# A change to a kernel

A Trainium2 kernel in raw Bass. Each change is traced through the code before it is run; then its result is given, and at the end why.

## The kernel

This version passes the check below. Parts that the changes do not touch are left out, as marked.

~~~python
from contextlib import ExitStack
import concourse.bass as bass
from concourse import mybir
F32 = mybir.dt.float32
BF16 = mybir.dt.bfloat16
I32 = mybir.dt.int32
ALU = mybir.AluOpType
ACT = mybir.ActivationFunctionType
AX = mybir.AxisListType
P = 128
STEPS = 4
CH = 4
# ... lines 13 to 15 left out
J1 = 25
# ... lines 17 to 28 left out
    def __init__(self, engine, sem, base=0):
        self.engine, self.sem, self.base, self.n = engine, sem, base, 0
# ... lines 31 to 34 left out
def pairs(engine, total, body):
    with engine.Fori(0, total // 2) as i:
        body(i * 2, 0, i)
        body(i * 2 + 1, 1, i)
    if total % 2:
        body(total - 1, 0, total // 2)
def pairs_after_first(engine, total, body):
    body(0, 0, 0, True)
    if total > 2:
        with engine.Fori(0, (total - 1) // 2) as i:
            body(i * 2 + 1, 1, i, False)
            body(i * 2 + 2, 0, i + 1, False)
    if total % 2 == 0:
        body(total - 1, 1, total // 2 - 1, False)
def gnn_program(nc, x, src, dst, attr, weight, w_bond, b_bond, w_ih, w_hh, b_ih, b_hh, out):
    N, D = x.shape
    E = src.shape[0]
    KA = attr.shape[1]
    assert D == 32 and KA == 16 and E % (P * J1) == 0
    HB = up(N, P) // P
# ... lines 55 to 57 left out
    IT1 = T1 // J1
# ... lines 59 to 67 left out
    NT = J3 * CPT
    NGR = IT3 // GI
    GW = GI * NT
    assert T3 * P < BIG and T2 * P < BIG and HB <= P and HB * D <= 7 * 512 and NT == P and T2 % 4 == 0
    r3 = nc.dram_tensor("edges_by_node", [T3 * P, W3], F32).ap()
    m2 = nc.dram_tensor("messages_by_bucket", [T2 * P, D + 1], F32).ap()
    st = nc.dram_tensor("chunk_sums", [NCH, D], F32).ap()
    ht = nc.dram_tensor("h_table", [HG * P, D], F32).ap()
# ... lines 76 to 81 stand in the diff
            return outer.enter_context(nc.semaphore(name))
        def alloc(stack):
            def sb(name, shape, dt=F32):
                return stack.enter_context(nc.sbuf_tensor(name, shape, dt))
            def pb(name, shape, dt=F32):
                return stack.enter_context(nc.psum_tensor(name, shape, dt))
            return sb, pb
        sb, _ = alloc(outer)
        iota_b = sb("iota_b", [P, P], BF16)
        iota1_b = sb("iota1_b", [P, P], BF16)
        iota1_f = sb("iota1_f", [P, P])
        part_f = sb("part_f", [P, 1])
        ident_f = sb("ident_f", [P, P])
        ident_b = sb("ident_b", [P, P], BF16)
        after_b = sb("after_b", [P, P], BF16)
        rest_b = sb("rest_b", [P, P], BF16)
        before_f = sb("before_f", [P, P])
        before_b = sb("before_b", [P, P], BF16)
        ones_f = sb("ones_f", [P, P])
        minus2 = sb("minus2", [P, 1])
        ones_b = sb("ones_b", [P, P], BF16)
# ... lines 103 to 113 left out
        def hold(engine):
            engine.sem_inc(s_seen, 1)
# ... lines 116 to 120 left out
        with ExitStack() as sort:
            sb, pb = alloc(sort)
            lo_s = sb("lo_s", [P, IT1 + 1, J1], BF16)
            hi_s = sb("hi_s", [P, IT1 + 1, J1], BF16)
            lo_d = sb("lo_d", [P, IT1 + 1, J1], BF16)
            hi_d = sb("hi_d", [P, IT1 + 1, J1], BF16)
            groups = [(a, a + JG) for a in range(0, J1, JG)]
            def onehots(eng, out, key, width):
                n = out.shape[1]
                return eng.tensor_tensor(out, iota_b[:, 0:width].unsqueeze(1).broadcast_to([P, n, width]),
                                         key.unsqueeze(2).broadcast_to([P, n, width]), ALU.is_equal)
# ... lines 132 to 137 stand in the diff
            s_zero = sem("zeros_made")
            s_fill = sem("tables_cleared")
            s_oh_v = sem("onehots_by_vector")
            s_oh_a = sem("onehots_by_scalar")
# ... lines 142 to 144 left out
            with ExitStack() as c1:
                sb, pb = alloc(c1)
                oh_s = [sb(f"oh_s{b}", [P, J1, P], BF16) for b in range(2)]
                oh_hs = [sb(f"oh_hs{b}", [P, J1, HB], BF16) for b in range(2)]
                oh_hd = [sb(f"oh_hd{b}", [P, J1, HB], BF16) for b in range(2)]
                oh_d = [sb(f"oh_d{b}", [P, J1, P], BF16) for b in range(2)]
                dist = sb("distance", [P, J1, P], BF16)
                key_v = [sb(f"key_v{b}", [P, 3, J1], BF16) for b in range(2)]
# ... lines 153 to 158 stand in the diff
                iota_i = sb("iota_i", [P, P], I32)
                part_i = sb("part_i", [P, 1], I32)
                pnode_s = pb("pnode_s", [P, P])
                pnode_d = pb("pnode_d", [P, P])
                block = c1.enter_context(nc.Block())
                @block.sync
                def _(sp):
# ... lines 166 to 171 stand in the diff
                        flat = table.rearrange("(p a) w -> p (a w)", p=P)
                        for at in range(0, flat.shape[1], 3200):
                            m = min(3200, flat.shape[1] - at)
                            sp.dma_start(flat[:, at:at + m], zeros[:, 0:m]).then_inc(s_fill, 16)
# ... lines 176 to 181 stand in the diff
                    pool.iota(part_i[:], [[1, 1]], base=0, channel_multiplier=1).then_inc(s_iota, 1)
                    pool.memset(zeros[:], 0.0).then_inc(s_iota, 1)
                    pool.memset(one_fill[:], 1.0).then_inc(s_iota, 1)
                    pool.wait_ge(s_iota, 4)
                    pool.sem_inc(s_zero, 1)
                @block.vector
                def _(dve):
# ... lines 189 to 191 left out
                    ch(dve.tensor_copy(iota_b[:], iota_i[:]))
                    ch(dve.tensor_copy(part_f[:], part_i[:]))
                    ch(dve.tensor_scalar(iota1_f[:], iota_f[:], 1.0, None, ALU.add))
                    ch(dve.tensor_scalar(ident_f[:], iota_f[:], part_f[:, 0:1], None, ALU.is_equal))
                    ch(dve.tensor_copy(ident_b[:], ident_f[:]))
                    ch(dve.tensor_scalar(before_f[:], iota_f[:], part_f[:, 0:1], None, ALU.is_gt))
                    ch(dve.tensor_copy(before_b[:], before_f[:]))
                    ch(dve.tensor_scalar(after_b[:], iota_f[:], part_f[:, 0:1], None, ALU.is_lt))
                    ch(dve.tensor_scalar(rest_b[:], iota_f[:], part_f[:, 0:1], None, ALU.is_le))
                    ch(dve.memset(ones_f[:], 1.0))
                    ch(dve.memset(minus2[:], -2.0))
                    ch(dve.memset(zrow[:], 0.0))
                    ch(dve.memset(oh_s[1][:, 0, :], 0.0))
                    dve.sem_inc(s_const, 1)
                    for keys in (lo_s, hi_s, lo_d, hi_d):
                        ch(dve.memset(keys[:, IT1], 0.0))
                    for n, (hi, lo) in enumerate(((hi_s, lo_s), (hi_d, lo_d))):
                        dve.wait_ge(s_keys, 16 * (n + 1))
                        ch(dve.tensor_scalar(tmp_i[:], key_i[:], 7, None, ALU.logical_shift_right))
# ... lines 211 to 216 stand in the diff
                        dve.wait_ge(s_cnt, it + 1)
                        st_ = Chain(dve, s_cv, it * 3 + base)
                        for k, key in enumerate((lo_s, hi_s, hi_d)):
                            st_(dve.tensor_copy(key_v[b][:, k, :], of(key, it)))
                        onehots(dve, oh_s[b][:], key_v[b][:, 0, :], P)
                        onehots(dve, oh_hs[b][:], key_v[b][:, 1, :], HB)
                        onehots(dve, oh_hd[b][:], key_v[b][:, 2, :], HB).then_inc(s_oh_v, 1)
                    pairs(dve, IT1, build)
                    ch.n += 3 * IT1
                    dve.wait_ge(s_cnt, IT1 + 2)
# ... lines 227 to 230 left out
                def _(act):
                    act.wait_ge(s_split, 2)
                    def build(it, b, i):
                        act.wait_ge(s_cnt, it + 1)
                        act.mul(neg[b][:], of(lo_d, it), -1.0).then_inc(s_neg, 1)
                        act.wait_ge(s_neg, it + 1)
                        act.wait_ge(s_oh_a, it)
                        for u in range(J1):
                            last = act.activation(dist[:, u, :], iota_b[:], ACT.Abs, bias=neg[b][:, u:u + 1], scale=1.0)
                        last.then_inc(s_dist, 1)
                        act.wait_ge(s_dist, it + 1)
                        act.activation(oh_d[b][:], dist[:], ACT.Relu, bias=ones_f[:, 0:1], scale=-1.0).then_inc(s_oh_a, 1)
                    pairs(act, IT1, build)
                @block.tensor
                def _(pe):
# ... lines 246 to 249 left out
                    def count(it, b, i):
                        pe.wait_ge(s_oh_v, it + 1)
                        pe.wait_ge(s_oh_a, it + 1)
                        for u in range(J1):
                            pe.matmul(pnode_s[:, 0:HB], oh_s[b][:, u, :], oh_hs[b][:, u, :], start=False, stop=False, skip_group_check=True)
                            last = pe.matmul(pnode_d[:, 0:HB], oh_d[b][:, u, :], oh_hd[b][:, u, :], start=False, stop=False, skip_group_check=True)
                        last.then_inc(s_cnt, 1)
# ... lines 257 to 263 left out
            with ExitStack() as c2:
                sb, pb = alloc(c2)
# ... lines 266 to 272 left out
                first = sb("first_chunk", [P, HB])
                colsum = sb("colsum", [P, HB])
                t1 = sb("plan_tmp", [P, HB])
                ps = pb("plan_psum", [P, 512])
# ... lines 277 to 284 left out
                def _(dve):
                    ch = Chain(dve, s_cv, steps_v[0])
                    one = ones_f[:, 0:1].broadcast_to([P, HB])
                    def product(*job):
                        jobs.append(job)
                        dve.sem_inc(s_pv, 1)
# ... lines 291 to 342 left out
                def _(pe):
                    for n, job in enumerate(jobs):
                        pe.wait_ge(s_pv, n + 1)
                        if job[0] == "transpose":
                            pe.transpose(job[1], job[2], ident_f[:]).then_inc(s_pp, 1)
# ... lines 348 to 392 stand in the diff
                place = [sb(f"place{b}", [P, J1], I32) for b in range(2)]
                slot = sb("slot", [P, J1])
# ... lines 395 to 493 stand in the diff
                        act.copy(row[b][:, :, W_WEIGHT], wt[b][:])
                        act.copy(row[b][:, :, W_DST].bitcast(I32), di[b][:])
                        act.add(row[b][:, :, W_LO_D], of(lo_d, it), 1.0).then_inc(s_row, 1)
                    pairs(act, IT1, body)
# ... lines 498 to 529 stand in the diff
                        for q in (2, 3):
                            ch(dve.scalar_tensor_tensor(out=quarter[:], in0=slot[:], scalar=float(q * QS), in1=quarter[:],
                                                        op0=ALU.is_ge, op1=ALU.add))
                        ch(dve.scalar_tensor_tensor(out=si[:], in0=quarter[:], scalar=-float(QS), in1=slot[:],
                                                    op0=ALU.mult, op1=ALU.add))
# ... lines 535 to 545 left out
                    def place_m2_a(ch, b):
                        ch(dve.tensor_copy(si[:], bpos[b][:]))
# ... lines 548 to 551 left out
                        ch(dve.tensor_tensor(ti[:], ti[:], pos, ALU.bitwise_or))
                        ch(dve.tensor_scalar(si[:], si[:], 7 + L2, 7 + L2, ALU.logical_shift_right, ALU.logical_shift_left))
                        dve.tensor_tensor(pos, si[:], ti[:], ALU.bitwise_or).then_inc(s_place, 1)
# ... lines 555 to 592 stand in the diff
                    ch = Chain(dve, s_v3, last * KP + base)
                    for n in range(len(stages)):
                        place_stage(n, ch, last, last % 2, last // 2)
                @block.gpsimd
                def _(pool):
                    for h in range(HB):
                        pool.indirect_dma_start(
                            out=flags, out_offset=bass.IndirectOffsetOnAxis(ap=flag_at[:, h:h + 1], axis=0),
# ... lines 601 to 610 left out
                    pool.wait_ge(s_sc[0], 16 * J1 * ((IT1 + 1) // 2))
                    pool.wait_ge(s_sc[1], 16 * J1 * (IT1 // 2))
                    pool.wait_ge(s_flag, 16 * HB)
        lay = ExitStack()
        with lay:
# ... lines 616 to 631 left out
            def norm_relu(dve, ch, xin, xout, tmp):
# ... lines 633 to 638 left out
                dve.sem_inc(s_sq, 1)
# ... lines 640 to 646 left out
            with ExitStack() as c6:
                sb, pb = alloc(c6)
# ... lines 649 to 683 left out
                def _(dve):
                    ch = Chain(dve, s_cv, steps_v[0])
                    ch(dve.memset(xs[:, FULL:HG, :], 0.0)) if FULL < HG else None
                    dve.sem_inc(s_xz, 1)
                    ch(dve.memset(wx[:], 0.0))
                    dve.sem_inc(s_wz, 1)
# ... lines 690 to 697 left out
                    dve.sem_inc(s_xz, 1)
# ... lines 699 to 735 left out
            GPB = 2
            NB = J3 // GPB
            RING = 4
            KC = K1 * CPT
            with ExitStack() as c7:
                sb, pb = alloc(c7)
# ... lines 742 to 773 left out
                def _(sp):
                    def step(s):
                        def group(n0, ng, b, i, g, past):
                            for j in range(GI):
                                sp.wait_ge(s_a, n0 + j + 1)
                                sp.wait_ge(s_hb, n0 + j + 1)
                                sp.dma_start(rec[j][:], rows3[bass.ds(g * GI + j, 1)].rearrange("a p w -> (a p) w")).then_inc(s_rec[j], 16)
                            sp.wait_ge(s_scan, ng + 1)
                            sp.dma_start(fl[b][:], flag_rows[bass.ds(g, 1)].rearrange("a q c -> (a q) c")
                                         .unsqueeze(1).broadcast_to([NQ, QP, GW])).then_inc(s_fl[b], 16)
# ... lines 784 to 786 left out
                        for q in range(NQ - 1):
                            sp.dma_start(cr[:, q, :], st[QC * (q + 1) - 1:QC * (q + 1), :].broadcast_to([P, D])).then_inc(s_cr, 16)
# ... lines 789 to 796 left out
                def _(pool):
                    def step(s):
# ... lines 799 to 817 left out
                        for g in range(NG):
                            for h in range(g * GB, (g + 1) * GB):
                                pool.indirect_dma_start(
                                    out=sums[:, h, :], out_offset=None, in_=st,
                                    in_offset=bass.IndirectOffsetOnAxis(ap=last_chunk[:, h:h + 1], axis=0)).then_inc(s_g[g], 16)
                    nsteps(pool, step)
                @block.vector
                def _(dve):
# ... lines 826 to 833 left out
                    dve.sem_inc(s_a, GI)
                    dve.sem_inc(s_hb, GI)
                    dve.sem_inc(s_scan, 2)
                    def step(s):
                        def make_a(n, ng, j, b):
                            dve.wait_ge(s_rec[j], ng * 16 + 16)
                            dve.wait_ge(s_t, n * NB + NB)
                            dve.tensor_tensor(am[b][:], rec[j][:, :, 0:K1].unsqueeze(3).broadcast_to([P, J3, K1, CPT]),
                                              mask_ps.unsqueeze(1).unsqueeze(1).broadcast_to([P, J3, K1, CPT]),
                                              ALU.mult).then_inc(s_a, 1)
                        def scan(ng, b, uses):
# ... lines 845 to 848 left out
                            dve.tensor_tensor_scan(sc[b][:], fl[b][:], pm[:, 0:GW],
                                                   sc[1 - b][:, GW - 1:GW], ALU.mult, ALU.add).then_inc(s_scan, 1)
# ... lines 851 to 872 left out
                        def aggregate(g):
# ... lines 874 to 877 left out
                            for q in range(NQ - 1):
                                ch(dve.tensor_tensor(crt[:], cr[:, q, :].unsqueeze(1).broadcast_to([P, GB, D]),
                                                     spans[:, q, c].unsqueeze(2).broadcast_to([P, GB, D]), ALU.mult))
                                add = dve.tensor_tensor(agg, agg, crt[:], ALU.add)
                                if q < NQ - 2:
                                    ch(add)
                                else:
                                    add.then_inc(s_agg, 1)
                                    dve.wait_ge(s_agg, s * NG + g + 1)
                        def update(g):
# ... lines 888 to 891 left out
                            dve.tensor_tensor(tn[:], tn[:], pg[:, 0:GB, 2 * D:3 * D], ALU.add).then_inc(s_pre, 1)
# ... lines 893 to 895 left out
                            dve.tensor_tensor(h, tw[:], tn[:], ALU.add).then_inc(s_new, 1)
# ... lines 897 to 905 left out
                def _(pe):
                    pe.sem_inc(s_t, 2 * NB)
                    pe.sem_inc(s_msg, 2)
                    pe.sem_inc(s_tr, 2)
                    def step(s):
                        def weigh(ng, b, copied, part):
# ... lines 912 to 914 left out
                            for k in range(K1 * part // GI, K1 * (part + 1) // GI):
                                last = pe.matmul(pm[:, 0:GW], wb[:, k, :], ts[b][:, k, :], start=(k == 0), stop=(k == K1 - 1))
                            if part == GI - 1:
                                last.then_inc(s_msg, 1)
                        def turn_scan(ng, b):
# ... lines 920 to 922 left out
                            for t in range(GI):
                                last = pe.transpose(px[:, t, :], sc[b][:, t * NT:(t + 1) * NT], ident_f[:])
                            last.then_inc(s_tr, 1)
                        def group(n0, ng, b, i, g_, past):
                            for j in range(GI):
                                pe.wait_ge(s_a, n0 + (j + GI + 1))
                                pe.wait_ge(s_hb, n0 + (j + GI + 1))
                                for g in range(NB):
# ... lines 931 to 935 left out
                                    for u in range(g * GPB, (g + 1) * GPB):
                                        at = (u - g * GPB) * KC
                                        last = pe.matmul(pt[g % RING][:, at:at + KC], hq[j % 2][:, u, :, :].rearrange("p q d -> p (q d)"),
                                                         am[j % 2][:, u, :, :].rearrange("p k c -> p (k c)"), start=True, stop=True)
                                    last.then_inc(s_t, 1)
# ... lines 941 to 945 left out
                        for g in range(NG):
                            pe.wait_ge(s_agg, s * NG + g + 1)
                            pe.wait_ge(s_ct, s * NG + g)
                            for h in range(GB):
                                last = pe.transpose(pt[h // 4][0:2 * D + 2, (h % 4) * P:(h % 4 + 1) * P],
                                                    cat[:, g * GB + h, :], ident_f[:])
                            last.then_inc(s_catt, 1)
                            pe.wait_ge(s_ct, s * NG + g + 1)
                            pe.wait_ge(s_pre, s * NG + g)
                            for h in range(GB):
                                last = pe.matmul(pg[:, h, :], ct[:, h, :], wx[:], start=True, stop=True)
                            last.then_inc(s_gate, 1)
                    nsteps(pe, step)
                @block.scalar
                def _(act):
                    act.sem_inc(s_ts, RING)
                    act.sem_inc(s_sc, 1)
                    def step(s):
                        def store(ng, b, uses, g_):
                            act.wait_ge(s_tr, ng + 3)
                            act.wait_ge(s_st[b], uses * (16 * GI))
                            act.copy(sct[b][:], px[:]).then_inc(s_sc, 1)
# ... lines 968 to 971 left out
                        def spread_h(n, ng, j):
                            act.wait_ge(s_hg[j], ng * (16 * J3) + 16 * J3)
                            act.wait_ge(s_t, n * NB + NB)
                            for q in range(NQ):
                                k = slice(q * QP, (q + 1) * QP)
                                last = act.copy(hq[j % 2][k, :, q, :], hb[j][k, :, :])
                            last.then_inc(s_hb, 1)
                        def group(n0, ng, b, i, g_, past):
                            act.wait_ge(s_msg, ng + 1)
                            for j in range(GI):
                                spread_h(n0 + j, ng, j)
                                for g in range(NB):
# ... lines 984 to 987 left out
                                    at = j * NT + g * w
# ... lines 989 to 994 left out
                        for g in range(NG):
# ... lines 996 to 998 left out
                            act.copy(ct[:, 4:GB, :], pt[1][0:2 * D + 2, 0:(GB - 4) * P].rearrange("p (h l) -> p h l", l=P)).then_inc(s_ct, 1)
# ... lines 1000 to 1028 left out
            with ExitStack() as c8:
                sb, pb = alloc(c8)
# ... lines 1031 to 1059 left out
                def _(sp):
# ... lines 1061 to 1065 left out
                    def spread(g, b, i):
                        sp.wait_ge(s_gt, g + 1)
                        for j in range(GI):
                            sp.dma_start(gl[b][:, j, :].rearrange("c (q d) -> c q d", d=D),
                                         gx_rows[bass.ds(g * GI + j, 1)].rearrange("a c q d -> (a c) q d")).then_inc(s_gl[b], 16)
                        sp.wait_ge(s_gsc, g + 1)
                        sp.dma_start(fl[b][:], flag_rows[bass.ds(g, 1)].rearrange("a q c -> (a q) c")
                                     .unsqueeze(1).broadcast_to([NQ, QP, GW])).then_inc(s_fl2[b], 16)
                    def rows(g, b, i):
                        for j in range(GI):
                            sp.wait_ge(s_mm, (g * GI + j) * MP + MP)
                            sp.dma_start(rec[j][:], rows3[bass.ds(g * GI + j, 1)].rearrange("a p w -> (a p) w")).then_inc(s_rl[j], 16)
                            if j == 0:
                                sp.wait_ge(s_gst[b], i * (16 * GI) + 16 * GI)
                            sp.dma_start(ge[j][:].rearrange("p u d -> p (u d)"),
                                         gs_chunks[bass.ds(g * GI + j, 1)].rearrange("a k w -> (a k) w")
                                         .unsqueeze(1).broadcast_to([NQ * CPT, CH, J3 * D])).then_inc(s_ge[j], 16)
                    message_groups(sp, spread, rows)
                @block.vector
                def _(dve):
# ... lines 1086 to 1088 left out
                    dve.sem_inc(s_xz2, 1)
# ... lines 1090 to 1096 left out
                    dve.sem_inc(s_sq, 1)
# ... lines 1098 to 1103 left out
                    dve.sem_inc(s_g7, 1)
# ... lines 1105 to 1108 left out
                    dve.sem_inc(s_sv, 1)
# ... lines 1110 to 1156 left out
                def _(pe):
# ... lines 1158 to 1161 left out
                    def spread(g, b, i):
# ... lines 1163 to 1165 left out
                        for j in range(GI):
                            last = pe.transpose(pgt[:, j * NT:(j + 1) * NT], gl[b][:, j, :], ident_f[:])
# ... lines 1168 to 1171 left out
                        for j in range(GI):
                            last = pe.transpose(pgb[:, j, :], gpm[:, j, :], ident_f[:])
# ... lines 1174 to 1202 left out
            with ExitStack() as c9:
                sb, pb = alloc(c9)
# ... lines 1205 to 1227 left out
                def _(dve):
                    dve.memset(zero[:], 0.0).then_inc(s_z8, 1)
                    def build(it, b, i):
                        dve.wait_ge(s_ldn[b], i * 16 + 16)
                        dve.wait_ge(s_sum, it + 1)
                        for u in range(J2):
                            last = dve.tensor_scalar(on[b][:, u, :], iota1_f[:], mr[b][:, u, D:D + 1], None, ALU.is_equal)
                        last.then_inc(s_on, 1)
# ... lines 1236 to 1242 left out
                def _(pe):
# ... lines 1244 to 1247 left out
                    def body(it, b, i):
                        regs = [hi_registers(pe, pack_d, it * G + g) for g in range(G)]
                        pe.wait_ge(s_on, it + 1)
                        for u in range(J2):
                            last = pe.matmul(acc[:, bass.ds(regs[u // 4][u % 4] * D, D)], on[b][:, u, :], mr[b][:, u, 0:D],
                                             start=False, stop=False, skip_group_check=True)
                        last.then_inc(s_sum, 1)
# ... lines 1255 to 1273 left out
~~~

## The check

Each version is built for the chip and then run in the instruction-level simulator with its race detector on. The run must end, and the outputs must be finite and agree with the reference within bounds. A version can fail by a data race, a semaphore race, a deadlock, NaN or inf, wrong values, a read of memory that it has not written, or a refusal by the build. The simulator fills memory that was never written with NaN and refuses most reads of bytes that still belong to an earlier tile. The race detector takes semaphore waits and drains, with what follows from them, as order. Queue order serves between TensorE's matmuls and transposes, except in the row-tile case below; on another engine it does not order a compute instruction's write after an earlier compute instruction's read, whatever the distance. It also counts as data races, when nothing orders them, two engines on one PSUM bank and 32-partition quadrant, reads included; two matmuls from different row tiles of one tiling mode into one bank and quadrant; and two Pool instructions in which different Q7 cores both read or both write the same 16 partitions, the cores being counted from each operand's start partition. A wait on an engine's compute instruction covers its earlier compute instructions. Most reads of SBUF or PSUM bytes last written under another tensor's name are refused, padding included.

## Change 1, to the kernel above

~~~diff
--- before.py
+++ after.py
@@ -76,6 +76,8 @@
     gx = nc.dram_tensor("g_by_chunk", [NCH, D], F32).ap()
     gs = nc.dram_tensor("g_of_every_chunk", [NCH, D], F32).ap()
     flags = nc.dram_tensor("carry_flags", [NCH, 1], F32).ap()
+    keys_d = nc.dram_tensor("source_keys", [E], F32).ap()
+    lo_d_s = nc.dram_tensor("source_low_keys", [E], BF16).ap()
     outer = ExitStack()
     with outer:
         def sem(name):
@@ -132,6 +134,7 @@
             def of(keys, it):
                 return keys[:, bass.ds(it, 1), :].rearrange("p a u -> p (a u)")
             s_keys = sem("keys_loaded")
+            s_tab = sem("key_tables_stored")
             s_iota = sem("iotas_made")
             s_const = sem("constants_made")
             s_split = sem("keys_split")
@@ -153,6 +156,7 @@
                 neg = [sb(f"neg_lo_d{b}", [P, J1]) for b in range(2)]
                 key_i = sb("key_i", [P, IT1, J1], I32)
                 tmp_i = sb("tmp_i", [P, IT1, J1], I32)
+                key_fl = sb("key_as_float", [P, IT1, J1])
                 zeros = sb("zeros", [P, 3200])
                 one_fill = sb("one_fill", [P, NCH // P])
                 iota_f = sb("iota_f", [P, P])
@@ -166,6 +170,8 @@
                     sp.dma_start(key_i[:], src.rearrange("(i p u) -> p i u", p=P, u=J1)).then_inc(s_keys, 16)
                     sp.wait_ge(s_split, 1)
                     sp.dma_start(key_i[:], dst.rearrange("(i p u) -> p i u", p=P, u=J1)).then_inc(s_keys, 16)
+                    sp.dma_start(keys_d.rearrange("(i p u) -> p i u", p=P, u=J1), key_fl[:]).then_inc(s_tab, 16)
+                    sp.dma_start(lo_d_s.rearrange("(i p u) -> p i u", p=P, u=J1), lo_s[:, 0:IT1]).then_inc(s_tab, 16)
                     sp.wait_ge(s_zero, 1)
                     n = 0
                     for table in (r3, m2, gx):
@@ -176,6 +182,7 @@
                             n += 1
                     sp.dma_start(flags.rearrange("(p a) w -> p (a w)", p=P), one_fill[:]).then_inc(s_fill, 16)
                     sp.wait_ge(s_fill, 16 * (n + 1))
+                    sp.wait_ge(s_tab, 32)
                 @block.gpsimd
                 def _(pool):
                     pool.iota(iota_i[:], [[1, P]], base=0, channel_multiplier=0).then_inc(s_iota, 1)
@@ -211,6 +218,8 @@
                         ch(dve.tensor_copy(hi[:, 0:IT1], tmp_i[:]))
                         ch(dve.tensor_scalar(tmp_i[:], key_i[:], 127, None, ALU.bitwise_and))
                         ch(dve.tensor_copy(lo[:, 0:IT1], tmp_i[:]))
+                        if n == 0:
+                            ch(dve.tensor_copy(key_fl[:], key_i[:]))
                         dve.sem_inc(s_split, 1)
                     base = steps_v[0] + ch.n
                     def build(it, b, i):
@@ -348,45 +357,53 @@
                         else:
                             pe.matmul(job[0], job[1], job[2], start=True, stop=True).then_inc(s_pp, 1)
             s_ld = [sem(f"edges_loaded{b}") for b in range(2)]
+            s_kr = [sem(f"key_rows_loaded{b}") for b in range(2)]
+            s_lo = [sem(f"low_key_rows_loaded{b}") for b in range(2)]
             s_row = sem("rows_made")
             s_sc = [sem(f"rows_scattered{b}") for b in range(2)]
             s_v3 = sem("place_chain")
             s_flag = sem("flags_scattered")
             s_init = sem("starts_in_psum")
-            s_ob = sem("onehots_built")
+            s_cst = sem("constants_in_psum")
+            s_kv = sem("keys_copied")
+            s_oh = sem("src_onehots_built")
             s_obd = sem("dst_onehots_built")
-            s_nd = sem("dst_keys_negated")
-            s_dd = sem("dst_distances_made")
-            s_kv = sem("keys_copied")
-            s_tp = sem("onehots_transposed")
-            s_ev = sem("transposes_copied")
-            s_same = sem("src_row_in_psum")
+            s_abs = sem("distances_from_low_keys")
+            s_ot = sem("transposed_onehots_built")
+            s_bx = sem("earlier_of_bucket")
+            s_bxr = sem("earlier_of_bucket_read")
+            s_bp = sem("bucket_places_summed")
             s_nf = sem("next_free_copied")
+            s_add = sem("tiles_added")
             s_look = sem("slots_looked_up")
-            s_add = sem("tile_added")
-            s_bx = sem("earlier_of_bucket")
-            s_bxr = sem("bucket_place_read")
-            s_lr = sem("slot_read")
+            s_lr = sem("slots_read")
+            s_lk = sem("slots_summed")
             s_rp = sem("repetitions_counted")
             s_place = sem("places_made")
             with ExitStack() as c3:
                 sb, pb = alloc(c3)
+                S = 5
+                NS = J1 // S
+                BATCHES = ((0, 2), (2, S))
+                NB3 = len(BATCHES)
                 at_ = [sb(f"attr{b}", [P, J1, KA]) for b in range(2)]
                 wt = [sb(f"weight{b}", [P, J1]) for b in range(2)]
                 di = [sb(f"dst{b}", [P, J1], I32) for b in range(2)]
                 row = [sb(f"row{b}", [P, J1, W3]) for b in range(2)]
-                key_v = [sb(f"key3_{b}", [P, 2, J1], BF16) for b in range(2)]
-                key_f = [sb(f"key3_f{b}", [P, 3, J1]) for b in range(2)]
-                key_t = [sb(f"key_t{b}", [2 * J1, P], BF16) for b in range(2)]
-                row_of = sb("row_of", [2 * J1, J1, P], BF16)
-                negd = [sb(f"neg_hi_d{b}", [P, J1]) for b in range(2)]
-                distd = [sb(f"distance3_{b}", [P, HB], BF16) for b in range(2)]
+                key_v = [sb(f"key3_{b}", [P, 3, J1], BF16) for b in range(2)]
+                key_f = [sb(f"key3_f{b}", [P, J1]) for b in range(2)]
+                key_row = [sb(f"key_row{b}", [P, P * J1]) for b in range(2)]
+                lo_row = [sb(f"low_key_row{b}", [P, P * J1], BF16) for b in range(2)]
+                dist3 = [sb(f"distance3_{b}", [P, S, P], BF16) for b in range(2)]
+                ot_f = [sb(f"ot_f{b}", [P, J1, P]) for b in range(2)]
                 o_lo = [sb(f"o_lo{b}", [P, J1, P], BF16) for b in range(2)]
                 o_hi = [sb(f"o_hi{b}", [P, J1, HB], BF16) for b in range(2)]
-                o_bd = [sb(f"o_bd{b}", [P, J1, HB], BF16) for b in range(2)]
-                ot_f = [sb(f"ot_f{b}", [P, P]) for b in range(2)]
-                nfs = [sb(f"next_free{b}", [P, HB]) for b in range(2)]
-                junk = sb("junk", [P, HB])
+                o_bd = sb("o_bd", [P, 2 * J1 + S, HB], BF16)
+                neg_part = sb("neg_part", [P, 1])
+                nfs = [sb(f"next_free{k}", [P, HB]) for k in range(NB3)]
+                junk = sb("junk", [P, 3, P], BF16)
+                prod_b = sb("earlier_times_bucket", [P, S, HB])
+                prod_l = sb("slots_times_bucket", [P, S, HB])
                 rep_ = [sb(f"repetitions{b}", [P, J1]) for b in range(2)]
                 look = [sb(f"looked_up{b}", [P, J1]) for b in range(2)]
                 bpos = [sb(f"bucket_place{b}", [P, J1]) for b in range(2)]
@@ -395,99 +412,104 @@
                 quarter = sb("quarter", [P, J1])
                 si = sb("slot_i", [P, J1], I32)
                 ti = sb("slot_t", [P, J1], I32)
-                ptp = [pb(f"ptp{b}", [P, 8, P], BF16) for b in range(2)]
-                psame = [pb(f"psame{b}", [P, 512]) for b in range(2)]
-                plook = [pb(f"plook{b}", [P, 512]) for b in range(2)]
+                plook = [pb(f"plook{k}", [P, 512]) for k in range(2)]
+                pcon = pb("constants_psum", [P, 4, P])
                 nextf = pb("nextf", [P, 512])
                 nextb = pb("nextb", [P, 512])
                 block = c3.enter_context(nc.Block())
                 LS = QP.bit_length() - 1
                 L3 = J3.bit_length() - 1
                 L2 = J2.bit_length() - 1
-                def ring(b, u):
-                    return (b * J1 + u) % 2
+                EI = P * J1
+                SW = S * HB
+                def bank(ps):
+                    return ps[:, 0:SW].rearrange("p (j h) -> p j h", h=HB)
+                def dst_tiles(first, n):
+                    return o_bd[:, first:first + n, :].rearrange("p j h -> p (j h)")
                 @block.sync
                 def _(sp):
+                    def low_keys(it, b):
+                        sp.wait_ge(s_ot, it * NS + NS)
+                        sp.dma_start(lo_row[b][:], lo_d_s[bass.ds(it * EI, EI)].unsqueeze(0).broadcast_to([P, EI])).then_inc(s_lo[b], 16)
                     def load(it, b, i):
+                        low_keys(it, b)
+                        e = bass.ds(it * EI, EI)
+                        sp.wait_ge(s_rp, it * NS + NS)
+                        sp.dma_start(key_row[b][:], keys_d[e].unsqueeze(0).broadcast_to([P, EI])).then_inc(s_kr[b], 16)
                         sp.wait_ge(s_row, it + 1)
-                        e = bass.ds(it * (P * J1), P * J1)
                         sp.dma_start(at_[b][:], attr[e, :].rearrange("(p u) k -> p u k", p=P)).then_inc(s_ld[b], 16)
                         sp.dma_start(wt[b][:], weight[e].rearrange("(p u) -> p u", p=P)).then_inc(s_ld[b], 16)
                         sp.dma_start(di[b][:], dst[e].rearrange("(p u) -> p u", p=P)).then_inc(s_ld[b], 16)
                     pairs(sp, IT1, load)
+                    sp.wait_ge(s_ot, IT1 * NS + NS)
+                    sp.dma_start(lo_row[IT1 % 2][:], lo_d_s[0:EI].unsqueeze(0).broadcast_to([P, EI])).then_inc(s_lo[IT1 % 2], 16)
+                    sp.wait_ge(s_lo[IT1 % 2], 16 * (IT1 // 2 + 1))
                 @block.tensor
                 def _(pe):
                     pe.matmul(nextf[:, 0:HB], ident_f[:], slots[:], start=True, stop=False, skip_group_check=True)
-                    pe.matmul(nextb[:, 0:HB], ident_f[:], starts[:], start=True, stop=False, skip_group_check=True).then_inc(s_init, 1)
-                    def body(it, b, i):
-                        def turn(u):
-                            k = ring(b, u)
-                            if u <= 1:
-                                pe.wait_ge(s_ob, it * J1 + u + 1)
-                            if u == 0:
+                    for j in range(S):
+                        last = pe.matmul(nextb[:, j * HB:(j + 1) * HB], ident_f[:], starts[:], start=True, stop=False, skip_group_check=True)
+                    last.then_inc(s_init, 1)
+                    def body(it, b, i, first):
+                        for s in range(NS):
+                            t = it * NS + s
+                            at = b * J1 + s * S
+                            if s == 0:
+                                pe.wait_ge(s_obd, it + 1)
+                            if first and s == 0:
+                                for r in range(1, S):
+                                    pe.matmul(nextb[:, r * HB:SW], ones_b[:], dst_tiles(0, S - r), start=False, stop=False, skip_group_check=True)
+                            else:
+                                pe.wait_ge(s_bxr, t)
+                                was = at - S if s or b else 2 * J1 - S
                                 hold(pe)
-                                pe.transpose(ptp[k][0:2 * J1, 1, :], key_v[b][:].rearrange("p a u -> p (a u)"), ident_b[:])
-                            pe.transpose(ptp[k][:, 0, :], o_lo[b][:, u, :], ident_b[:]).then_inc(s_tp, 1)
-                        def rest(u):
-                            pe.wait_ge(s_bxr, it * J1 + u + 1)
-                            pe.matmul(nextb[:, 0:HB], rest_b[:], o_bd[b][:, u, :], start=False, stop=False, skip_group_check=True)
-                        turn(0)
-                        for u in range(J1):
-                            t, k = it * J1 + u, ring(b, u)
-                            if u:
-                                rest(u - 1)
-                            if u == 0:
-                                pe.wait_ge(s_obd, t + 1)
-                            pe.matmul(nextb[:, 0:HB], before_b[:], o_bd[b][:, u, :], start=False, stop=False,
+                                pe.matmul(nextb[:, 0:SW], rest_b[:], dst_tiles(was, S), start=False, stop=False, skip_group_check=True)
+                                for r in range(1, S):
+                                    pe.matmul(nextb[:, 0:SW], ones_b[:], dst_tiles(was + r, S), start=False, stop=False, skip_group_check=True)
+                            pe.matmul(nextb[:, 0:SW], before_b[:], dst_tiles(at, S), start=False, stop=False,
                                       skip_group_check=True).then_inc(s_bx, 1)
-                            if u + 1 < J1:
-                                turn(u + 1)
-                            pe.wait_ge(s_ev, t + 3)
-                            pe.matmul(psame[k][:, 0:P], row_of[:, u, :], key_t[b][:], start=True, stop=True).then_inc(s_same, 1)
-                            pe.wait_ge(s_nf, t + 1)
-                            pe.matmul(nextf[:, 0:HB], o_lo[b][:, u, :], o_hi[b][:, u, :], start=False, stop=False,
-                                      skip_group_check=True).then_inc(s_add, 1)
-                            pe.matmul(plook[k][:, 0:HB], ot_f[k][:], nfs[k][:], start=True, stop=True).then_inc(s_look, 1)
-                        rest(J1 - 1)
-                    pe.sem_inc(s_look, 2)
-                    pairs(pe, IT1, body)
+                            if s == 0:
+                                pe.wait_ge(s_oh, it * 2 + 2)
+                            pe.wait_ge(s_ot, t + 1 + 2 * NS)
+                            for k, (j0, j1) in enumerate(BATCHES):
+                                pe.wait_ge(s_nf, t * NB3 + k + 1)
+                                hold(pe)
+                                for j in range(j0, j1):
+                                    last = pe.matmul(nextf[:, 0:HB], o_lo[b][:, s * S + j, :], o_hi[b][:, s * S + j, :], start=False, stop=False,
+                                                     skip_group_check=True)
+                                last.then_inc(s_add, 1)
+                                if k == 0:
+                                    pe.wait_ge(s_lr, t + 1)
+                                    hold(pe)
+                                for j in range(j0, j1):
+                                    last = pe.matmul(plook[(b + s) % 2][:, j * HB:(j + 1) * HB], ot_f[b][:, s * S + j, :], nfs[k][:],
+                                                     start=True, stop=True, skip_group_check=True)
+                            last.then_inc(s_look, 1)
+                    pairs_after_first(pe, IT1, body)
                 @block.scalar
                 def _(act):
                     act.sem_inc(s_row, 2)
-                    act.sem_inc(s_ev, 2)
+                    act.sem_inc(s_ot, 2 * NS)
+                    act.mul(neg_part[:], part_f[:], -1.0).then_inc(s_abs, 1)
                     act.wait_ge(s_init, 1)
-                    def negate(it, b):
-                        act.mul(negd[b][:], of(hi_d, it), -1.0).then_inc(s_nd, 1)
-                    def build_bd(it, b, u):
-                        t, k = it * J1 + u, ring(b, u)
-                        if u == 0:
-                            act.wait_ge(s_nd, it + 1)
-                        act.activation(distd[k][:], iota_b[:, 0:HB], ACT.Abs, bias=negd[b][:, u:u + 1], scale=1.0).then_inc(s_dd, 1)
-                        act.wait_ge(s_dd, t + 1)
-                        act.activation(o_bd[b][:, u, :], distd[k][:], ACT.Relu, bias=ones_f[:, 0:1], scale=-1.0).then_inc(s_obd, 1)
-                    negate(0, 0)
-                    build_bd(0, 0, 0)
-                    build_bd(0, 0, 1)
+                    def transposed(it, b, i, s):
+                        t = it * NS + s
+                        if s == 0:
+                            act.wait_ge(s_lo[b], i * 16 + 16)
+                        by_tile = lo_row[b][:].rearrange("l (p u) -> l u p", u=J1)
+                        act.wait_ge(s_abs, t + 1)
+                        act.activation(dist3[s % 2][:], by_tile[:, s * S:(s + 1) * S, :], ACT.Abs, bias=neg_part[:, 0:1], scale=1.0).then_inc(s_abs, 1)
+                        act.wait_ge(s_abs, t + 2)
+                        act.activation(ot_f[b][:, s * S:(s + 1) * S, :], dist3[s % 2][:], ACT.Relu, bias=ones_f[:, 0:1], scale=-1.0).then_inc(s_ot, 1)
+                    for s in range(NS):
+                        transposed(0, 0, 0, s)
                     def body(it, b, i):
-                        def copy(u):
-                            t, k = it * J1 + u, ring(b, u)
-                            act.wait_ge(s_tp, t + 1)
-                            if u == 0:
-                                act.copy(key_t[b][:], ptp[k][0:2 * J1, 1, :])
-                            act.copy(ot_f[k][:], ptp[k][:, 0, :]).then_inc(s_ev, 1)
-                        copy(0)
-                        for u in range(J1):
-                            t, k = it * J1 + u, ring(b, u)
-                            act.wait_ge(s_add, t)
-                            act.copy(nfs[k][:], nextf[:, 0:HB]).then_inc(s_nf, 1)
-                            if u + 1 < J1:
-                                copy(u + 1)
-                            if u == J1 - 3:
-                                negate(it + 1, 1 - b)
-                            if u + 2 < J1:
-                                build_bd(it, b, u + 2)
-                            else:
-                                build_bd(it + 1, 1 - b, u + 2 - J1)
+                        for s in range(NS):
+                            for k in range(NB3):
+                                c = (it * NS + s) * NB3 + k
+                                act.wait_ge(s_add, c)
+                                act.copy(nfs[k][:], nextf[:, 0:HB]).then_inc(s_nf, 1)
+                            transposed(it + 1, 1 - b, i + b, s)
                         act.wait_ge(s_ld[b], i * 48 + 48)
                         act.wait_ge(s_sc[b], i * (16 * J1))
                         act.copy(row[b][:, :, 0:KA], at_[b][:])
@@ -498,32 +520,35 @@
                 @block.vector
                 def _(dve):
                     KP = 18
-                    AHEAD = 3
                     c0 = Chain(dve, s_v3)
                     c0(dve.memset(row[0][:, :, W_ONE], 1.0))
                     c0(dve.memset(row[1][:, :, W_ONE], 1.0))
-                    for u in range(J1):
-                        c0(dve.tensor_scalar(row_of[:, u, :], part_f[0:2 * J1, 0:1].broadcast_to([2 * J1, P]), float(u), float(P),
-                                             ALU.is_equal, ALU.mult))
-                        c0(dve.scalar_tensor_tensor(out=row_of[:, u, :], in0=part_f[0:2 * J1, 0:1].broadcast_to([2 * J1, P]),
-                                                    scalar=float(u + J1), in1=row_of[:, u, :], op0=ALU.is_equal, op1=ALU.add))
+                    c0(dve.tensor_scalar(pcon[:, 0, :], iota1_f[:], -1.0, None, ALU.add))
+                    c0(dve.memset(pcon[:, 1:3, :], 1.0))
+                    c0(dve.tensor_copy(pcon[:, 3, :], after_b[:]))
                     base = c0.n
                     dve.sem_inc(s_lr, 2)
-                    dve.sem_inc(s_rp, 2)
+                    dve.sem_inc(s_rp, 2 * NS)
                     dve.sem_inc(s_place, 2)
                     dve.wait_ge(s_init, 1)
                     def take_keys(it, b):
-                        for n, key in enumerate((hi_s, lo_s)):
+                        for n, key in enumerate((lo_s, hi_s, hi_d)):
                             dve.tensor_copy(key_v[b][:, n, :], of(key, it)).then_inc(s_kv, 1)
-                        for n, key in enumerate((lo_s, hi_s)):
-                            dve.tensor_copy(key_f[b][:, n, :], of(key, it)).then_inc(s_kv, 1)
-                        dve.wait_ge(s_kv, it * 5 + 4)
-                        dve.scalar_tensor_tensor(out=key_f[b][:, 2, :], in0=key_f[b][:, 1, :], scalar=float(P), in1=key_f[b][:, 0, :],
+                        dve.wait_ge(s_kv, it * 4 + 3)
+                        dve.scalar_tensor_tensor(out=key_f[b][:], in0=key_v[b][:, 1, :], scalar=float(P), in1=key_v[b][:, 0, :],
                                                  op0=ALU.mult, op1=ALU.add).then_inc(s_kv, 1)
-                        dve.wait_ge(s_kv, it * 5 + 5)
-                    def build(it, b, u):
-                        dve.tensor_scalar(o_lo[b][:, u, :], iota_b[:], key_f[b][:, 0, u:u + 1], None, ALU.is_equal)
-                        dve.tensor_scalar(o_hi[b][:, u, 0:HB], iota_b[:, 0:HB], key_f[b][:, 1, u:u + 1], None, ALU.is_equal).then_inc(s_ob, 1)
+                    def equal(out, n, width, key):
+                        return dve.tensor_tensor(out, pcon[:, 0, 0:width].unsqueeze(1).broadcast_to([P, n, width]),
+                                                 key.unsqueeze(2).broadcast_to([P, n, width]), ALU.is_equal)
+                    def build_dst(it, b):
+                        if b == 0:
+                            equal(o_bd[:, 2 * J1:, :], S, HB, key_v[b][:, 2, 0:S])
+                        equal(o_bd[:, b * J1:(b + 1) * J1, :], J1, HB, key_v[b][:, 2, :]).then_inc(s_obd, 1)
+                    def build_lo(it, b):
+                        equal(o_lo[b][:], J1, P, key_v[b][:, 0, :]).then_inc(s_oh, 1)
+                    def build_hi(it, b):
+                        equal(o_hi[b][:], J1, HB, key_v[b][:, 1, :]).then_inc(s_oh, 1)
+                    builds = (take_keys, build_dst, build_lo, build_hi)
                     def place_r3_a(ch, b):
                         ch(dve.tensor_tensor(slot[:], look[b][:], rep_[b][:], ALU.add))
                         ch(dve.tensor_scalar(quarter[:], slot[:], float(QS), None, ALU.is_ge))
@@ -555,38 +580,50 @@
                     stages = (place_r3_a, place_r3_b, place_r3_c, place_m2_a, place_m2_b)
                     def place_stage(n, ch, it, b, i):
                         if n == 0:
-                            dve.wait_ge(s_lr, it * J1 + J1 + 2)
-                            dve.wait_ge(s_bxr, it * J1 + J1)
-                            dve.wait_ge(s_rp, it * J1 + J1 + 2)
+                            dve.wait_ge(s_lk, it * NS + NS)
+                            dve.wait_ge(s_bp, it * NS + NS)
+                            dve.wait_ge(s_rp, it * NS + 3 * NS)
                             dve.wait_ge(s_sc[b], i * (16 * J1))
                             dve.wait_ge(s_place, it + 2)
                         stages[n](ch, b)
                     take_keys(0, 0)
-                    for u in range(AHEAD):
-                        build(0, 0, u)
+                    dve.wait_ge(s_kv, 4)
+                    for n in (1, 2, 3):
+                        builds[n](0, 0)
                     def body(it, b, i, first):
                         ch = Chain(dve, s_v3, (it - 1) * KP + base) if not first else None
-                        for u in range(J1):
-                            t, k = it * J1 + u, ring(b, u)
+                        by_tile = key_row[b][:].rearrange("l (p u) -> l u p", u=J1)
+                        for s in range(NS):
+                            t = it * NS + s
+                            tiles = slice(s * S, (s + 1) * S)
                             dve.wait_ge(s_bx, t + 1)
-                            dve.tensor_tensor_reduce(out=junk[:], in0=nextb[:, 0:HB], in1=o_bd[b][:, u, :], scale=1.0, scalar=0.0,
-                                                     op0=ALU.mult, op1=ALU.add, accum_out=bpos[b][:, u:u + 1]).then_inc(s_bxr, 1)
-                            dve.wait_ge(s_same, t + 1)
-                            dve.scalar_tensor_tensor(out=psame[k][:, 0:P], in0=psame[k][:, 0:P], scalar=key_f[b][:, 2, u:u + 1],
-                                                     in1=after_b[:], op0=ALU.is_equal, op1=ALU.mult,
-                                                     accum_out=rep_[b][:, u:u + 1]).then_inc(s_rp, 1)
-                            if u == J1 - AHEAD - 1:
-                                take_keys(it + 1, 1 - b)
-                            if u + AHEAD < J1:
-                                build(it, b, u + AHEAD)
-                            else:
-                                build(it + 1, 1 - b, u + AHEAD - J1)
-                            dve.wait_ge(s_look, t + 3)
-                            dve.tensor_tensor_reduce(out=plook[k][:, 0:HB], in0=plook[k][:, 0:HB], in1=o_hi[b][:, u, :],
-                                                     scale=1.0, scalar=0.0, op0=ALU.mult, op1=ALU.add,
-                                                     accum_out=look[b][:, u:u + 1]).then_inc(s_lr, 1)
-                            if not first and u % 4 == 2 and u // 4 < len(stages):
-                                place_stage(u // 4, ch, it - 1, 1 - b, i + b - 1)
+                            if s == 0:
+                                dve.wait_ge(s_obd, it + 1)
+                            dve.tensor_tensor(prod_b[:], bank(nextb), o_bd[:, b * J1 + s * S:b * J1 + s * S + S, :], ALU.mult).then_inc(s_bxr, 1)
+                            if s == 0:
+                                dve.wait_ge(s_kr[b], i * 16 + 16)
+                                dve.wait_ge(s_kv, it * 4 + 4)
+                            for j0, j1 in BATCHES:
+                                for j in range(j0, j1):
+                                    u, m = s * S + j, j - j0 + 1
+                                    last = dve.scalar_tensor_tensor(out=junk[:, 0:m, :], in0=by_tile[:, u - m + 1:u + 1, :], scalar=key_f[b][:, u:u + 1],
+                                                                    in1=pcon[:, 4 - m:4, :], op0=ALU.is_equal, op1=ALU.mult,
+                                                                    accum_out=rep_[b][:, u:u + 1])
+                            last.then_inc(s_rp, 1)
+                            dve.wait_ge(s_bxr, t + 1)
+                            dve.tensor_reduce(bpos[b][:, tiles], prod_b[:], AX.X, ALU.add).then_inc(s_bp, 1)
+                            if s == 1:
+                                dve.wait_ge(s_kv, it * 4 + 8)
+                            if s < len(builds):
+                                builds[s](it + 1, 1 - b)
+                            dve.wait_ge(s_look, t + 1)
+                            if s == 0:
+                                dve.wait_ge(s_oh, it * 2 + 2)
+                            dve.tensor_tensor(prod_l[:], bank(plook[(b + s) % 2]), o_hi[b][:, tiles, :], ALU.mult).then_inc(s_lr, 1)
+                            if not first:
+                                place_stage(s, ch, it - 1, 1 - b, i + b - 1)
+                            dve.wait_ge(s_lr, t + 3)
+                            dve.tensor_reduce(look[b][:, tiles], prod_l[:], AX.X, ALU.add).then_inc(s_lk, 1)
                         assert first or ch.n == KP, ch.n
                     pairs_after_first(dve, IT1, body)
                     last = IT1 - 1
~~~

### Trace

1. The hunks in order.
 - DRAM: `keys_d` [E] F32 and `lo_d_s` [E] BF16 are added.
 - Count block: `s_tab`, `key_fl`, one more chained copy, two stores and `wait_ge(s_tab, 32)`.
 - Row block semaphores: `s_kr`, `s_lo`, `s_cst`, `s_oh`, `s_abs`, `s_ot`, `s_bp`, `s_lk` added; `s_ob`, `s_nd`, `s_dd`, `s_tp`, `s_ev`, `s_same` gone.
 - Row block buffers: `S`=5, `NS`=5, batches (0,2),(2,5); `key_row`, `lo_row`, `dist3`, `ot_f`, `o_bd` [P,55,HB], `nfs`, `junk`, `prod_b`, `prod_l`.
 - PSUM: `plook` x2, `pcon`, `nextf`, `nextb`: five banks.
 - SP loads broadcast key rows; PE keeps five `nextb` column groups; ACT makes transposed one-hots; DVE works per five tiles.

2. Are the stored tables complete? `key_fl` is copied from `key_i` in a chained step before `sem_inc(s_split, 1)`, so the copy has ended before the second load overwrites `key_i`. SP waits for `s_split` 1 before both stores, and `lo_s[:, 0:IT1]` was written in the same pass. `wait_ge(s_tab, 32)` needs both full counts. Edge it*3200+p*25+u is stored there and read back as `"l (p u) -> l u p"`, so the layouts match.

3. SP loads. `s_ot` starts at 10. `low_keys(it)` waits for it*5+5, so five per iteration are done through it-2, the last user of `lo_row[b]`. For it=0 and 1 it passes at once. `key_row` waits likewise on `s_rp`, also started at 10. The last load goes to `lo_row[IT1 % 2]` and is awaited by SP itself. Each buffer has its own semaphore. Closed.

4. ACT: does Abs overwrite `dist3[0]` while Relu still reads it, when s=4 is followed by s=0? `s_abs` t+1 covers only the earlier Abs. Between them ACT does the k=0 copy, PE waits for its `s_nf`, and ACT waits for the following `s_add` before the k=1 copy. A wait on the k=0 copy covers the earlier Relu. In the prologue, s=2 waits for Abs of s=1, which lies after Relu of s=0. Both cases are ordered.

5. `nextf`, `nfs`, `plook`. At t=0, copy c=0 needs `s_add` 0, PE needs `s_nf` 1, copy c=1 needs `s_add` 1, PE needs `s_nf` 2. At t=7 the numbers are c=14, 15 and waits 15, 16. `nfs[k]` is rewritten after `s_add` c, whose matmul follows the lookup matmuls of batch c-2. `plook[(b + s) % 2]` equals t parity because NS is odd; PE's `s_lr` t+1 with start 2 covers the product of t-2. No cycle appears.

6. DVE buffers. `prod_b` is rewritten after the `s_lr` t+3 wait of the previous step, which covers its reduce. `prod_l` is rewritten after `s_bxr` t+1, which covers the previous reduce of it. `junk` is written five times with no wait and never read: write after write on one in-order engine. The stated rule names only a write after a read as unordered, so this stays a small doubt. `scalar_tensor_tensor` and the products have one PSUM tensor input each, which is legal. The `pcon` bank belongs to DVE alone and is 2048 bytes.

7. Repetition counting. For m=3, `pcon[:, 1:4]` is ones, ones, `after_b`: earlier tiles of the batch count whole and the own tile counts partitions below. `nextf` holds tiles before the batch. This agrees with the lookup.

8. `nextb` algebra. Before the first products, column group j should hold starts + tiles 0..j-1 in full + `before_b` of tile j. The loop over r adds `dst_tiles(0, S - r)` from column r*HB, so group j receives tiles j-r: correct. Later steps add rest of was+j, ones of was+j+1..was+j+4, then before of at+j. At an even iteration `was`=45 reaches tile 54, and 50..54 hold the copy of the new tiles 0..4. Build of `o_bd[1-b]` at s=1 follows `s_bx` of that step, after PE's last read. The additions are correct if every write accumulates.

9. Does each write accumulate? The initial code is `for j in range(S): ... pe.matmul(nextb[:, j * HB:(j + 1) * HB], ident_f[:], starts[:], start=True, stop=False, ...)`: five starts in one bank. The Trainium skill's PSUM page states that `first_mm` clears the written bits of the entire 2 KiB bank on the quadrants written, leaving the data, and that a later matmul without it overwrites where the bit is clear. After j=0 the bits of columns 0..HB are set. j=1 clears them and sets HB..2HB. After j=4 only columns 4HB..5HB have set bits; groups 0..3 hold `starts` as data with clear bits.

10. The first trip then runs: r=1 writes columns HB..5HB with `start=False`. Groups 1, 2, 3 have clear bits and are overwritten by the counts of tiles 0, 1, 2; group 4 adds. Group 0 stays clear until `before_b` writes 0..5HB, and it too is overwritten. Bits are then set, so every later trip accumulates onto a base without `starts`. No printed line reseeds them. The old code had one start in this bank, and `plook` with `start=True` per j is harmless since nothing accumulates there.

11. Consequence. `prod_b`, which is `nextb` times the destination one-hot, is summed into `bpos`, which for tiles j=0..3 of every five comes out short by the bucket's start. The places in `messages_by_bucket` pile up near zero and buckets mix, while j=4 tiles are right. Positions are small nonnegative integers inside the table, and tables are zero filled, so the values stay finite. Messages are attributed to wrong slots or overwritten. How the detector treats colliding scattered rows is not shown.

12. Remaining: SW = 5*HB must fit 512; N is not printed, so this stays open. New SBUF of about 100 KiB replaces other buffers, and the total cannot be formed from the print. Forecast: the certain fault is the lost `starts` in four of five `nextb` groups on every schedule, met as wrong finite outputs; the `junk` rewrites and colliding scatters are lesser possibilities of a race.

Verdict before the run: it gives wrong values (chance of passing: 14 in 100).

### Result

The version read memory that it had not written, or went out of bounds.

~~~text
RuntimeError: Attempt to read data for sbuf tensor ones_b (id: 18) accessed memory that's uninitialized
~~~

## Trying a fix

The message says that `ones_b` (id 18) is read with bytes never written. It is an outer [P, P] BF16 tensor, but the printed constants write `ones_f` and never `ones_b`; any later write is likely behind the row block. The change makes the row block its reader: on the first trip `pe.matmul(nextb[:, r * HB:SW], ones_b[:], ...)` loads it as weights, and later steps do so again. A repair has to write all of it before PE's first read in the row block, and the count block's DVE constants are one place for that. The slip found in steps 9 and 10 waits behind it: five `start=True` seeds in the `nextb` bank. DVE therefore zeroes `nextb`, signals the unused `s_cst`, and PE seeds with `start=False`, correct whichever bits are set.

~~~diff
--- before.py
+++ after.py
@@ -207,4 +207,5 @@
                     ch(dve.tensor_scalar(rest_b[:], iota_f[:], part_f[:, 0:1], None, ALU.is_le))
                     ch(dve.memset(ones_f[:], 1.0))
+                    ch(dve.memset(ones_b[:], 1.0))
                     ch(dve.memset(minus2[:], -2.0))
                     ch(dve.memset(zrow[:], 0.0))
@@ -448,6 +449,7 @@
                 def _(pe):
                     pe.matmul(nextf[:, 0:HB], ident_f[:], slots[:], start=True, stop=False, skip_group_check=True)
+                    pe.wait_ge(s_cst, 1)
                     for j in range(S):
-                        last = pe.matmul(nextb[:, j * HB:(j + 1) * HB], ident_f[:], starts[:], start=True, stop=False, skip_group_check=True)
+                        last = pe.matmul(nextb[:, j * HB:(j + 1) * HB], ident_f[:], starts[:], start=False, stop=False, skip_group_check=True)
                     last.then_inc(s_init, 1)
                     def body(it, b, i, first):
@@ -527,4 +529,6 @@
                     c0(dve.memset(pcon[:, 1:3, :], 1.0))
                     c0(dve.tensor_copy(pcon[:, 3, :], after_b[:]))
+                    c0(dve.memset(nextb[:, 0:SW], 0.0))
+                    dve.sem_inc(s_cst, 1)
                     base = c0.n
                     dve.sem_inc(s_lr, 2)
~~~

`ones_b` is complete before the count block ends, and each `nextb` group keeps `starts`: a seed either overwrites a zero or adds to it. DVE waits for nothing of PE before `s_cst`, so no cycle arises, and `base = c0.n` takes in the extra chain step. The count block's extra step relies on left-out lines taking `ch.n`, as the change's own step does. The `junk` rewrites and faults not yet reached remain the main risk. Chance of passing: 72 in 100.

The patched version failed with a data race.

~~~text
RaceCondition: Single-core race (core 0)
WRITE(junk) without proper synchronization with prior op WRITE(junk) which is DVE instruction #844, but this WRITE is only synchronized with DVE instructions through #840.
Prior Instruction I-1663 : DVE TensorScalarPtr wait:S[keys_copied]>=4 out=[dt.bfloat16@junk_set:[[384, 128], [1, 128]], dt.float32@repetitions0_set:[[25, 128], [1, 1]]] in=[dt.float32@key_row0_set:[[3200, 128], [25, 128]], dt.float32@key3_f0_set:[[25, 128], [1, 1]], dt.float32@constants_psum_set+384:[[512, 128], [1, 128]]] op0=AluOpType.is_equal reverse0=False op1=AluOpType.mult reverse1=False apply_transpose=False is_tensor_scalar_addr=False is_scalar_tensor_tensor=True is_tensor_tensor_scan=False negate_second_output=False 
[cut]
~~~

### A second try, on top of the first

The first fault is gone: `ones_b` now reads as written, and another fault that it hid shows. The message, cut at its end, names two DVE writes of `junk`, the prior one #844 with order only through #840. Its operand at `constants_psum_set+384` is `pcon[:, 3:4]`, so m=1, and `repetitions0_set` stands without an offset, so u=0. The next calls write `junk[:, 0:m, :]` from slot 0 again with no wait, so step 6's doubt is the fault: queue order does not serve. Per step, m runs 1, 2, 1, 2, 3, nine slots together. Giving each j its own slots at 0, 1, 3, 4, 6 removes every overlap within a step. Across steps, the `s_lr` t+3 wait follows a product issued after the five calls and covers them. Waits between calls would serve too but add semaphore counts.

~~~diff
--- before.py
+++ after.py
@@ -403,5 +403,6 @@
                 neg_part = sb("neg_part", [P, 1])
                 nfs = [sb(f"next_free{k}", [P, HB]) for k in range(NB3)]
-                junk = sb("junk", [P, 3, P], BF16)
+                junk = sb("junk", [P, 9, P], BF16)
+                JUNK_AT = (0, 1, 3, 4, 6)
                 prod_b = sb("earlier_times_bucket", [P, S, HB])
                 prod_l = sb("slots_times_bucket", [P, S, HB])
@@ -611,5 +612,5 @@
                                 for j in range(j0, j1):
                                     u, m = s * S + j, j - j0 + 1
-                                    last = dve.scalar_tensor_tensor(out=junk[:, 0:m, :], in0=by_tile[:, u - m + 1:u + 1, :], scalar=key_f[b][:, u:u + 1],
+                                    last = dve.scalar_tensor_tensor(out=junk[:, JUNK_AT[j]:JUNK_AT[j] + m, :], in0=by_tile[:, u - m + 1:u + 1, :], scalar=key_f[b][:, u:u + 1],
                                                                     in1=pcon[:, 4 - m:4, :], op0=ALU.is_equal, op1=ALU.mult,
                                                                     accum_out=rep_[b][:, u:u + 1])
~~~

The five outputs of a step are now disjoint, and the waits on `s_lr` order each step's outputs before the next step's, also across iterations. The columns of `rep_` were already distinct. The new cost is 1536 bytes per partition of SBUF, whose total is not printed. The `nextb` seeding has built but its values are not yet confirmed, and a race later in the loop may still be hidden. Chance of passing: 76 in 100.

The patched version passed the check.

The run confirms that the `junk` race is gone, and with it that the `ones_b` fill and the zeroed `nextb` seeding give accepted values together; neither hunk was tested alone, and the patched version was not run on a chip. The last patch removes the race by disjoint outputs with no added wait. No printed line reads `junk`, so the order of these writes changes no value; what this patch mends is the order that the check demands. It gives up six more slots of `junk`, 1536 bytes per partition.

## Why change 1 failed

The rule for the first fault comes from the check: the bytes of a matmul's operands must be written before the matmul reads them. Before the change, the constant matrices among the row block's printed PE operands, such as `before_b` and `rest_b`, were ones that printed lines fill. By the code, a chip would multiply whatever bytes SBUF held into `nextb`, so the bucket places would be arbitrary. The chip case was not run.

The second fault rests on what the race detector takes as order: waits and drains. The run shows that on DVE it does not take queue order between two overlapping writes either, even of a buffer that nothing reads. Before the change `junk` was written once per tile. PE waited for that write's `s_bxr` before the matmul that raised `s_bx` for the next tile, and DVE waited for that `s_bx` before writing again.

The trace in hindsight. Step 1 listed the new buffers but omitted `ones_b`, an old name that gained new reads. Steps 8 and 10 then took the additions through it as counts, assuming that the matrix held ones.

Step 6 saw the `junk` rewrites but left them a small doubt, because the stated rule names only a write after a read. The second run decided it: write after write on DVE is reported too.

Steps 9 to 11 name a further fault, resting on the skill page's rule that `first_mm` clears the whole bank's bits. No run tested it by itself. The first run stopped at the read of `ones_b`, which by the code comes after the seeds but before a product could overwrite them, so the verdict of wrong values named a kind of failure that the run did not reach. The patched version lacks it: `nextb` is zeroed and every seed has `start=False`.

One number is wrong and one is unsupported. In step 8, `was` = 45 with r = 4 reads tiles 49 to 53, not up to 54. In step 12, "about 100 KiB" is given without a sum: `key_row`, `lo_row`, `dist3` and `ot_f` alone take 25,600 + 12,800 + 2,560 + 25,600 = 66,560 bytes per partition, and the other new buffers, such as `o_bd`, come on top.

To carry over. When a change makes an already allocated constant an operand of new instructions, find the line that fills that exact name before the first read; a filled tensor with a similar name proves nothing. Check a scratch output that is never read too: on an engine other than TensorE, the race detector wants overlapping writes to be ordered by waits or drains, or to have bytes of their own.
